# A change to a kernel

A Trainium2 kernel in raw Bass. Each change is traced through the code before it is run; then its result is given, and at the end why.

## The inputs

From the reference program:

~~~python
kernel_name = 'mk_seq_preln_d1_jaxref_r8_bb5e73'
~~~

The reference program's inputs, by name, type and shape:

~~~text
L0_attn_x: float32 [4, 1024, 128]
L0_attn_Wp: float32 [128, 128]
L0_attn_bp: float32 [128]
L0_attn_Wq: float32 [128, 128]
L0_attn_bq: float32 [128]
L0_attn_Wk: float32 [128, 128]
L0_attn_bk: float32 [128]
L0_attn_Wv: float32 [128, 128]
L0_attn_bv: float32 [128]
L0_attn_Wo: float32 [128, 128]
L0_attn_bo: float32 [128]
L0_ffn_shared_w1: float32 [512, 128]
L0_ffn_shared_b1: float32 [512]
L0_ffn_shared_w2: float32 [128, 512]
L0_ffn_shared_b2: float32 [128]
L0_ffn_router_w: float32 [8, 128]
L0_ffn_router_b: float32 [8]
L0_ffn_spec_w1: float32 [8, 512, 128]
L0_ffn_spec_b1: float32 [8, 512]
L0_ffn_spec_w2: float32 [8, 128, 512]
L0_ffn_spec_b2: float32 [8, 128]
~~~

## The kernel

This version passes the check below. Parts that the changes do not touch are left out, as marked.

~~~python
import concourse.bass as bass
from concourse import mybir
from contextlib import ExitStack
P = 128
BATCHES, SEQ, D = 4, 1024, 128
TOKENS = BATCHES * SEQ
HEADS = 16
HEAD_DIM = D // HEADS
NEIGH = 3
FF = 512
FC = FF // P
EXPERTS = 8
EPS = 1e-5
TB = SEQ // P
TILES = TOKENS // P
GROUPS = P // HEADS
GT = SEQ // GROUPS
SLOT = 512
SJ = SLOT // P
REGION = TOKENS + SLOT
PAD_ROW = EXPERTS * REGION
XG_ROWS = PAD_ROW + SLOT
ROW = D + 2
SLOT_TILES = 2 * TOKENS // SLOT + EXPERTS - 1
PAD_TOKEN = 4 * TOKENS
SH_TILES = TOKENS // SLOT
def preln_local_attention_moe(nc, x, attn_w, bo, sw1_t, sb1, sw2_t, sb2, rb,
# ... lines 28 to 30 left out
    ALU = mybir.AluOpType
    ACT = mybir.ActivationFunctionType
    X = mybir.AxisListType.X
    SCALE = float(HEAD_DIM) ** -0.5
    xg = nc.dram_tensor("rows_by_expert", (XG_ROWS, ROW), fp32, kind="Internal").ap()
    yg = nc.dram_tensor("expert_outputs", (2 * TOKENS, D), fp32, kind="Internal").ap()
    with ExitStack() as ctx:
        def sb(name, shape, dt=fp32):
            return ctx.enter_context(nc.sbuf_tensor(name, shape, dt))
        def sem(name):
            return ctx.enter_context(nc.semaphore(name))
        bank = [ctx.enter_context(nc.psum_tensor(f"bank{i}", [P, 512], fp32)) for i in range(8)]
        ident = sb("ident", [P, P])
        score_mask = sb("score_mask", [P, 2 * P - HEADS])
        expand = sb("expand", [P, GROUPS, P], fp32r)
        before = sb("before", [P, P], bf16)
# ... lines 47 to 55 left out
        def part_of(n):
            at[0] += n
            return attn_sb[:, at[0] - n:at[0]]
# ... lines 59 to 77 left out
        sb2_sb = sb("sb2_sb", [P, 1])
        raw = [sb(f"raw{i}", [P, FF]) for i in range(2)]
        sw = sb("sw", [P, 4, FF], fp32r)
        h_hi = sb("h_hi", [P, FC, SLOT], fp32r)
# ... lines 82 to 85 left out
        ARENA = 2 * SEQ + NEIGH * 512 + 3 * (SEQ + 2) + NEIGH * SEQ
        arena = sb("arena", [P, ARENA])
        at = [0]
        def piece(n):
            at[0] += n
            assert at[0] <= ARENA
            return arena[:, at[0] - n:at[0]]
# ... lines 93 to 105 left out
        yt = [piece(SLOT) for _ in range(2)]
# ... lines 107 to 152 left out
        TIN, DOWN, TOUT = 4, 5, 6
        SH_OUT = 7
# ... lines 155 to 158 left out
        W_LOADS = 16 * 3
# ... lines 160 to 189 left out
        t2_ready = sem("t2_ready")
        xt_hi_done, xt_lo_done = sem("xt_hi_done"), sem("xt_lo_done")
# ... lines 192 to 196 left out
        routed = sem("routed")
# ... lines 198 to 225 left out
        sh, ex = Phase("sh"), Phase("ex")
        block = ctx.enter_context(nc.Block())
        def chain(eng, signal):
            n = [0]
            def link(ins):
                n[0] += 1
                ins.then_inc(signal, 1)
                eng.wait_ge(signal, n[0])
            return link
        def wait(eng, signal, value):
            if not isinstance(value, int) or value > 0:
                eng.wait_ge(signal, value)
        def steady(eng, first, last, step):
            assert first % 2 == 0 and (last - first) % 2 == 1
            with eng.Fori(0, (last - first + 1) // 2) as pair:
                for par in range(2):
                    step(eng, pair * 2 + (first + par), par, pair + first // 2)
        def pipeline(eng, tiles, ahead, behind, step, done=0):
            first, last = behind + behind % 2, tiles - 1 - ahead
            if (last - first) % 2 == 0:
                last -= 1
            for i in range(done - ahead, first):
                step(eng, i, i % 2, i // 2)
            steady(eng, first, last, step)
            for i in range(last + 1, tiles + behind):
                step(eng, i, i % 2, i // 2)
        def runs(i, back, tiles):
            return not isinstance(i, int) or 0 <= i - back < tiles
        ACT_HIGH = (1, 3)
        WEIGHT_PIECES = 2 * (EXPERTS + 1)
        POOL_PRODUCTS = 1
        DVE_PIECES = (4, 4)
        PIECES_AT = [4, 6] + [0] * BATCHES
        HALF_GROUPS = GROUPS // 2
        LAST = GROUPS * (BATCHES - 1)
        def neighbours_of(buf, first, n):
            at = buf[:, first:first + n]
            return bass.AP(tensor=at.tensor, offset=at.offset, ap=[list(at.ap[0]), [1, NEIGH], [1, n]])
        def spread_at(use):
            return bank[3 + use % 2] if use < LAST else bank[(3, 4, 0, 1)[(use - LAST) % 4]]
        def weighted_at(c, half):
            return weighted if c < BATCHES - 1 or half == 0 else prod_as_weighted
        def shared_tiles(b):
            return range((b - 2) * SEQ // SLOT, (b - 1) * SEQ // SLOT) if b >= 2 else ()
        SH_FIRST_LEFT = (BATCHES - 2) * SEQ // SLOT
        SH_ROOMY = SH_FIRST_LEFT + 1
        def sh_bank(i, c):
            return bank[c % 2] if i < SH_ROOMY else bank[(0, 1, 3, 4)[c]]
        def sh_hidden(i, c):
            return raw[c % 2][:, :] if i < SH_ROOMY else h_sb[:, c, :]
        def sh_yt(i):
            return raw[0][:, :] if i < SH_ROOMY else yt[i % 2]
        def sh_chunk_before(i, c):
            return FC * i + c - (1 if i < SH_ROOMY else c if i == SH_ROOMY else 3)
        def raw_piece(n):
            if n < 2:
                src, dst = (sw1_t, sw2_t)[n], sw
                e = None
            else:
                e = (n - 2) // 2
                src, dst = (ew1_t, ew2_t)[n % 2][e], w_all[:, e]
            dst = sw[:, :, :] if e is None else w_all[:, e, :, :]
            return src, dst[:, 2 * (n % 2), :], dst[:, 2 * (n % 2) + 1, :]
# ... lines 289 to 323 left out
            def load_rows(sp, i, par, half):
                k = i + 2
                if runs(i, -2, SLOT_TILES):
                    wait(sp, ex.tin, k - 1)
                    wait(sp, ex.idx, k - 1)
                    row = sp.value_load(slot_row[0:1, bass.ds(k, 1)], min_val=0, max_val=PAD_ROW)
                    sp.dma_start(xs[par], xg[bass.ds(row, SLOT), :].rearrange("(j p) c -> p j c", p=P))\
                        .then_inc(ex.rows_in[par], 16)
            def load_tile(sp, i, par, half):
                load_weights(sp, i, par, half, 0)
                load_rows(sp, i, par, half)
                load_weights(sp, i, par, half, 1)
# ... lines 336 to 353 left out
        def _(pool):
# ... lines 355 to 361 left out
            def add_bo(b):
                pool.wait_ge(norm1, b + 1)
                pool.wait_ge(w_in, W_LOADS)
                xb = x_all[:, b * TB:(b + 1) * TB, :]
                g.tensor_tensor(xb, xb, bo_bc[:, :].unsqueeze(1).to_broadcast([P, TB, D]), ALU.add)\
                    .then_inc(bo_added, 1)
            def split_weights(n):
                _, hi, lo = raw_piece(n)
                pool.wait_ge(raw_in[n % 2], 16 * (n // 2 + 1))
                pool.wait_ge(raw_lo, n)
                g.tensor_tensor(hi, raw[n % 2][:, :], one[:, :].to_broadcast([P, FF]), ALU.mult).then_inc(raw_hi, 1)
                pool.wait_ge(raw_hi, n + 1)
                g.tensor_tensor(lo, raw[n % 2][:, :], hi.bitcast(fp32), ALU.subtract).then_inc(raw_lo, 1)
            def scale1(b):
                cols = slice(b * TB, (b + 1) * TB)
                pool.wait_ge(stat1, b + 1)
                link(g.tensor_scalar_add(rstd[:, cols], mv[:, cols, 1], EPS))
                g.tensor_tensor(rstd[:, cols], rstd[:, cols], half_neg[:, cols], ALU.pow).then_inc(pow1, 1)
            def products(b):
                pool.wait_ge(proj_out, 8 * b + 6)
                pool.wait_ge(halo_k, b + 1)
                pool.wait_ge(scores, b)
                g.tensor_tensor(prod, q_sb.unsqueeze(1).to_broadcast([P, NEIGH, SEQ]), neighbours_of(k_sb, 0, SEQ),
                                ALU.mult).then_inc(prod_done, 1)
# ... lines 386 to 405 left out
            link(g.tensor_copy(base[:, :], region_start[:, :]))
            link(g.iota(slot_no[:, :], pattern=[[1, SLOT_TILES]], base=0, channel_multiplier=0,
                        allow_small_or_imprecise_dtypes=True))
            g.memset(ends[:, :, :], 0.0).then_inc(const_ready, 1)
            for b in range(1, BATCHES):
                scale1(b)
            pieces = iter(range(sum(DVE_PIECES), WEIGHT_PIECES))
            for b in range(BATCHES + 2):
                if b < BATCHES:
                    add_bo(b)
                if POOL_PRODUCTS <= b < BATCHES:
                    products(b)
                for _ in range(PIECES_AT[b]):
                    split_weights(next(pieces))
                if b >= 2:
# ... lines 421 to 425 left out
                    pool.wait_ge(norm2, c + 1)
                    pool.wait_ge(routed, c + 1)
                    if c == BATCHES - 1:
                        link(g.memset(pad_rows, 0.0))
# ... lines 430 to 438 left out
            def put_tile(pool, i, par, half):
                k = i - 2
                if runs(i, 2, SLOT_TILES):
                    wait(pool, ex.y_out[par], (half - 1) * 16 * SJ)
                    pool.wait_ge(ex.idx, k + 1)
                    g.tensor_copy(y_row[par][:, :], y_rows[:, bass.ds(k * SJ, SJ)]).then_inc(ex.row, 1)
                    pool.wait_ge(ex.row, k + 1)
                    pool.wait_ge(ex.y, k + 1)
# ... lines 447 to 459 left out
        def _(act):
# ... lines 461 to 467 left out
            def transposed2(act, a, c):
                if 0 <= c < BATCHES:
                    for j in range(2):
                        act.wait_ge(t2_ready, 2 * c + j + 1)
                        a.activation(xt_hi[:, c * SEQ + j * 512:c * SEQ + (j + 1) * 512], bank[5 + j][:, :],
                                     ACT.Copy).then_inc(xt_hi_done, 1)
            def probs_high(act, a, c):
                if 0 <= c < BATCHES:
                    act.wait_ge(probs, c + 1)
                    wait(act, spread, GROUPS * c)
                    a.activation(p_hi[:, :, :], soft[:, :, :], ACT.Copy).then_inc(probs_hi, 1)
            def norm(b, src_tile, r, sh, dst, done):
                for t in range(TB):
                    last = a.activation(dst[:, t, 0:D], x_all[:, b * TB + t, :], ACT.Identity,
                                        bias=sh[:, src_tile + t:src_tile + t + 1],
                                        scale=r[:, src_tile + t:src_tile + t + 1])
                last.then_inc(done, 1)
            def norm1_batch(b):
                wait(act, proj_ready, 8 * (b - 1) + 2 if b else 0)
                act.wait_ge(shift1_done, b + 1)
                norm(b, b * TB, rstd, shift, xn, norm1)
            def load_function(function):
                col = warm_uses[0]
                warm_uses[0] += 1
                a.activation(warm[:, col:col + 1], mv[:, 0, 0:1], function)
            warm_uses = [0]
            def shared_gelu(i):
                for c in range(FC):
                    n = FC * i + c
                    act.wait_ge(sh.up, n + 1)
                    if i != SH_ROOMY:
                        wait(act, sh.h_lo, sh_chunk_before(i, c))
                    if c == 0 and i < SH_ROOMY:
                        act.wait_ge(raw_lo, WEIGHT_PIECES)
                        wait(act, sh.tout, i)
                    bias = sb1_sb[:, c:c + 1]
                    a.activation(sh_hidden(i, c), sh_bank(i, c)[:, :], ACT.Gelu_apprx_tanh, bias=bias)
                    wait(act, sh.down, n - FC + 1)
                    a.activation(h_hi[:, c, :], sh_bank(i, c)[:, :], ACT.Gelu_apprx_tanh, bias=bias)\
                        .then_inc(sh.gelu, 1)
            def shared_out(i):
                act.wait_ge(sh.down, FC * (i + 1))
                wait(act, sh.tout, i - 1)
                a.activation(sh_yt(i), bank[SH_OUT][:, :], ACT.Identity, bias=sb2_sb[:, 0:1]).then_inc(sh.yt, 1)
            norm1_batch(0)
            act.wait_ge(comb_ready, 1)
            a.activation(wcomb[:, :], bank[0][:, 0:3 * D], ACT.Copy).then_inc(comb_w, 1)
            def evacuate(b, j):
                act.wait_ge(proj_ready, 8 * b + j + 1)
                which = j // 2
                dst = (xnt, q_sb, k_sb[:, 1:], v_sb[b % 2][:, 1:])[which][:, (j % 2) * 512:(j % 2 + 1) * 512]
                if which == 0:
                    a.activation(dst, bank[j % 2][:, :], ACT.Copy).then_inc(proj_out, 1)
                else:
                    a.activation(dst, bank[j % 2][:, :], ACT.Identity, bias=bcomb[:, which - 1:which],
                                 scale=SCALE if which == 1 else 1.0).then_inc(proj_out, 1)
            def halo(b, buf, uses, done):
                act.wait_ge(proj_out, 8 * b + uses)
                a.activation(buf[:, 0:1], buf[:, SEQ:SEQ + 1], ACT.Copy)
                a.activation(buf[:, SEQ + 1:SEQ + 2], buf[:, 1:2], ACT.Copy).then_inc(done, 1)
            def exp_scores(c):
                act.wait_ge(shifted, c + 1)
                a.activation(soft[:, :, :], soft[:, :, :], ACT.Exp).then_inc(exps, 1)
# ... lines 531 to 560 left out
                for i in shared_tiles(b)[:1]:
                    shared_out(i)
                for i in shared_tiles(b)[1:]:
                    shared_gelu(i)
                if b >= 2:
                    load_function(ACT.Exp)
            exp_scores(BATCHES - 1)
            transposed2(act, a, BATCHES - 2)
            probs_high(act, a, BATCHES - 1)
            load_function(ACT.Gelu_apprx_tanh)
            for i in range(SH_FIRST_LEFT, SH_TILES):
                shared_out(i - 1)
                shared_gelu(i)
                if i == SH_FIRST_LEFT:
                    transposed2(act, a, BATCHES - 1)
            shared_out(SH_TILES - 1)
            def slot_act(act, i, par, half):
                ph, tiles = ex, SLOT_TILES
                if runs(i, -1, tiles):
                    k = i + 1
                    act.wait_ge(ph.tin, k + 1)
                    wait(act, ph.up, FC * (k - 1))
                    a.activation(xs_hi[1 - par], bank[TIN][:, :], ACT.Copy).then_inc(ph.xs_hi, 1)
                if runs(i, 0, tiles):
                    for c in range(FC):
                        act.wait_ge(ph.up, FC * i + c + 1)
                        wait(act, ph.h_lo, FC * (i - 1) + c + 1)
                        if c in ACT_HIGH:
                            wait(act, ph.down, FC * (i - 1) + c + 1)
                        bias = b_tile[:, bass.ds(i, 1), c:c + 1].rearrange("p a b -> p (a b)")
                        last = a.activation(h_sb[:, c, :], bank[c][:, :], ACT.Gelu_apprx_tanh, bias=bias)
                        if c in ACT_HIGH:
                            last = a.activation(h_hi[:, c, :], bank[c][:, :], ACT.Gelu_apprx_tanh, bias=bias)
                        last.then_inc(ph.gelu, 1)
                if runs(i, 2, tiles):
                    k = i - 2
                    act.wait_ge(ph.tout, k + 1)
                    wait(act, ph.y_out[par], (half - 1) * 16 * SJ)
                    a.activation(y_sb[par], bank[TOUT][:, :].rearrange("p (j d) -> p j d", j=SJ), ACT.Copy)\
                        .then_inc(ph.y, 1)
                if runs(i, 1, tiles):
                    k = i - 1
                    act.wait_ge(ph.down, FC * i)
                    wait(act, ph.tout, k - 1)
                    a.activation(yt[1 - par], bank[DOWN][:, :], ACT.Identity,
                                 bias=b_tile[:, bass.ds(k, 1), FC:FC + 1].rearrange("p a b -> p (a b)")).then_inc(ph.yt, 1)
            slot_act(act, -1, 1, -1)
            act.wait_ge(biases, FC + 1)
# ... lines 609 to 618 left out
        def _(dve):
# ... lines 620 to 630 left out
            def shift1(b):
                cols = slice(b * TB, (b + 1) * TB)
                dve.wait_ge(pow1, b + 1)
                v.scalar_tensor_tensor(shift[:, cols], mv[:, cols, 0], -1.0, rstd[:, cols], ALU.mult, ALU.mult)\
                    .then_inc(shift1_done, 1)
# ... lines 636 to 646 left out
            def softmax_shift(c):
                dve.wait_ge(scores, c + 1)
                wait(dve, probs_lo, c)
                s = scores_at.rearrange("p (n t) -> p n t", n=NEIGH)
                link(v.tensor_reduce(top[:, :], s.rearrange("p n t -> p t n"), X, ALU.max))
                v.tensor_tensor(soft[:, :, :], s, top[:, :].unsqueeze(1).to_broadcast([P, NEIGH, GT]),
                                ALU.subtract).then_inc(shifted, 1)
            def softmax(c):
                dve.wait_ge(exps, c + 1)
                link(v.tensor_reduce(inv[:, :], soft[:, :, :].rearrange("p n t -> p t n"), X, ALU.add))
                link(v.reciprocal(inv[:, :], inv[:, :]))
                v.tensor_tensor(soft[:, :, :], soft[:, :, :], inv[:, :].unsqueeze(1).to_broadcast([P, NEIGH, GT]),
                                ALU.mult).then_inc(probs, 1)
                dve.wait_ge(probs_hi, c + 1)
                v.tensor_tensor(p_lo[:, :, :], soft[:, :, :], p_hi[:, :, :].bitcast(fp32), ALU.subtract)\
                    .then_inc(probs_lo, 1)
            def products(b):
                dve.wait_ge(proj_out, 8 * b + 6)
                dve.wait_ge(halo_k, b + 1)
                wait(dve, scores, b)
                v.tensor_tensor(prod, q_sb.unsqueeze(1).to_broadcast([P, NEIGH, SEQ]), neighbours_of(k_sb, 0, SEQ),
                                ALU.mult).then_inc(prod_done, 1)
            def weigh(c, half):
                dve.wait_ge(halo_v, c + 1)
                for k in range(HALF_GROUPS):
                    use = GROUPS * c + HALF_GROUPS * half + k
                    dve.wait_ge(spread, use + 1)
                    if c < BATCHES - 1 or half == 0:
                        wait(dve, y_ready, 2 * c + half)
                    v.tensor_tensor(weighted_at(c, half)[:, :, k * GT:(k + 1) * GT],
                                    spread_at(use)[:, 0:NEIGH * GT].rearrange("p (n t) -> p n t", n=NEIGH),
                                    neighbours_of(v_sb[c % 2], (HALF_GROUPS * half + k) * GT, GT), ALU.mult)\
                        .then_inc(weighted_v, 1)
            def residual(c, j):
                dve.wait_ge(bo_added, c + 1)
                dve.wait_ge(y_ready, 2 * c + j + 1)
                part = x_all[:, c * TB + 4 * j:c * TB + 4 * j + 4, :]
                v.tensor_tensor(part, bank[5 + j][:, :].rearrange("p (t d) -> p t d", d=D), part, ALU.add)\
                    .then_inc(resid, 1)
                dve.wait_ge(resid, 2 * c + j + 1)
                for t in range(4 * j, 4 * j + 4):
                    last = v.bn_stats(st2[:, t, :], x_all[:, c * TB + t, :])
                if j == 1:
                    link(last)
                    for t in range(TB):
                        last = v.bn_aggr(mv2[:, t, :], st2[:, t, :])
                    link(last)
            def norm2_batch(c):
                link(v.tensor_scalar(rstd2[:, :], mv2[:, :, 1], EPS, None, ALU.add))
                link(v.tensor_scalar(neg_half[:, :], rstd2[:, :], -0.5, None, ALU.mult))
                link(v.tensor_single_scalar(guess[:, :], rstd2[:, :].bitcast(int32), 1, ALU.arith_shift_right))
                link(v.tensor_scalar(rstd2[:, :].bitcast(int32), guess[:, :], -1.0, float(0x5f3759df),
                                     ALU.mult, ALU.add))
                for _ in range(3):
                    link(v.tensor_tensor(square[:, :], rstd2[:, :], rstd2[:, :], ALU.mult))
                    link(v.tensor_tensor(square[:, :], square[:, :], neg_half[:, :], ALU.mult))
                    link(v.scalar_tensor_tensor(rstd2[:, :], square[:, :], 1.5, rstd2[:, :], ALU.add, ALU.mult))
                link(v.scalar_tensor_tensor(shift2[:, :], mv2[:, :, 0], -1.0, rstd2[:, :], ALU.mult, ALU.mult))
                if c >= 2:
                    dve.wait_ge(scattered[c - 2], 16 * 2 * TB)
                    dve.wait_ge(t2_ready, 2 * (c - 1))
                for t in range(TB):
                    last = v.tensor_scalar(rows[c % 2][:, t, 0:D], x_all[:, c * TB + t, :], rstd2[:, t:t + 1],
                                           shift2[:, t:t + 1], ALU.mult, ALU.add)
                last.then_inc(norm2, 1)
                dve.wait_ge(norm2, c + 1)
            def transposed2(c):
                for j in range(2):
                    dve.wait_ge(xt_hi_done, 2 * c + j + 1)
                    cols = slice(c * SEQ + j * 512, c * SEQ + (j + 1) * 512)
                    v.tensor_tensor(xt_lo[:, cols], bank[5 + j][:, :], xt_hi[:, cols].bitcast(fp32), ALU.subtract)\
                        .then_inc(xt_lo_done, 1)
            over = lambda m: m[:, :].unsqueeze(2).to_broadcast([P, TB, EXPERTS])
            by_expert = lambda m: m[:, :].unsqueeze(1).to_broadcast([P, TB, EXPERTS])
            def choose(c):
                dve.wait_ge(logits, c + 1)
                link(v.tensor_tensor(lg[:, :, :], logits_at[:, :, 0, :], by_expert(rb_bc), ALU.add))
                link(v.tensor_tensor(lg[:, :, :], logits_at[:, :, 1, :], lg[:, :, :], ALU.add))
                for best, sel in ((m1, sel1), (m2, sel2)):
                    link(v.tensor_reduce(best[:, :], lg[:, :, :], X, ALU.max))
                    link(v.tensor_tensor(cand[:, :, :], lg[:, :, :], over(best), ALU.is_ge))
                    link(v.tensor_tensor(cand[:, :, :], cand[:, :, :], by_expert(rank_weight), ALU.mult))
                    link(v.tensor_reduce(km[:, :], cand[:, :, :], X, ALU.max))
                    link(v.tensor_tensor(sel[:, :, :], cand[:, :, :], over(km), ALU.is_equal))
                    if sel is sel1:
                        if c >= 2:
                            dve.wait_ge(scattered[c - 2], 16 * 2 * TB)
                        link(v.tensor_scalar(rows[c % 2][:, :, D + 1], km[:, :], -1.0, float(EXPERTS), ALU.mult, ALU.add))
                        link(v.scalar_tensor_tensor(lg[:, :, :], sel1[:, :, :], -3.0e38, lg[:, :, :], ALU.mult, ALU.add))
                v.tensor_tensor(either[:, :, :], sel1[:, :, :], sel2[:, :, :], ALU.add).then_inc(chosen, 1)
                v.tensor_tensor(gap[:, c * TB:(c + 1) * TB], m2[:, :], m1[:, :], ALU.subtract).then_inc(gap_ready, 1)
            def place(c):
                tiles = slice(c * TB, (c + 1) * TB)
                dve.wait_ge(ranks, c + 1)
                link(v.tensor_tensor(slot_at[:, :, :], ranks_at, by_expert(base), ALU.add))
                link(v.tensor_tensor(base[:, :], counts_at, base[:, :], ALU.add))
                link(v.tensor_tensor(sel1[:, :, :], sel1[:, :, :], slot_at[:, :, :], ALU.mult))
                link(v.tensor_tensor(sel2[:, :, :], sel2[:, :, :], slot_at[:, :, :], ALU.mult))
                with nc.allow_low_precision(reason="row numbers are small integers"):
                    link(v.tensor_reduce(pos1[:, tiles], sel1[:, :, :], X, ALU.add))
                    v.tensor_reduce(pos2[:, tiles], sel2[:, :, :], X, ALU.add).then_inc(routed, 1)
                dve.wait_ge(routed, c + 1)
            def shared_split(i, chunks=range(FC)):
                for c in chunks:
                    n = FC * i + c
                    dve.wait_ge(sh.gelu, n + 1)
                    wait(dve, sh.down, n - FC + 1)
                    v.tensor_tensor(h_lo[:, c, :], sh_hidden(i, c), h_hi[:, c, :].bitcast(fp32),
                                    ALU.subtract).then_inc(sh.h_lo, 1)
            def shared_add(i):
                dve.wait_ge(sh.tout, i + 1)
                part = x_all[:, i * SJ:(i + 1) * SJ, :]
                v.tensor_tensor(part, bank[SH_OUT][:, :].rearrange("p (j d) -> p j d", j=SJ), part,
                                ALU.add).then_inc(sh.y, 1)
            def expert_ends():
                v.tensor_copy(pad_at[:, :], base[:, :]).then_inc(ends_known, 1)
            full = [P, SLOT_TILES, EXPERTS]
            def slot_tables():
                link(v.tensor_tensor(n_tiles[:, :], base[:, :], region_start[:, :], ALU.subtract))
                link(v.tensor_scalar(n_int[:, :], n_tiles[:, :], float(SLOT - 1), None, ALU.add))
                link(v.tensor_single_scalar(n_int[:, :], n_int[:, :], SLOT.bit_length() - 1, ALU.arith_shift_right))
                link(v.tensor_copy(n_tiles[:, :], n_int[:, :]))
                link(v.tensor_copy(ends[:, 0, 4:], n_int[:, :]))
                for k in range(3):
                    link(v.tensor_tensor(ends[:, k + 1, 4:], ends[:, k, 4:],
                                         ends[:, k, 4 - (1 << k):4 + EXPERTS - (1 << k)], ALU.add))
                link(v.tensor_tensor(passed, slot_no[:, :].unsqueeze(2).to_broadcast(full),
                                     ends[:, 3, 4:].unsqueeze(1).to_broadcast(full), ALU.is_ge))
                link(v.tensor_reduce(slot_expert[:, :], passed, X, ALU.add))
                link(v.tensor_tensor(passed_n, passed, n_tiles[:, :].unsqueeze(1).to_broadcast(full), ALU.mult))
                link(v.tensor_reduce(n_passed[:, :], passed_n, X, ALU.add))
                link(v.tensor_tensor(n_passed[:, :], slot_no[:, :], n_passed[:, :], ALU.subtract))
                link(v.tensor_scalar(row_of[:, :], slot_expert[:, :], float(REGION), None, ALU.mult))
                link(v.scalar_tensor_tensor(row_f[:, :], n_passed[:, :], float(SLOT), row_of[:, :],
                                            ALU.mult, ALU.add))
                link(v.tensor_scalar(slot_row[:, :], row_f[:, :], float(PAD_ROW), None, ALU.min))
                v.tensor_scalar(slot_w[:, :], slot_expert[:, :], float(EXPERTS - 1), None, ALU.min)\
                    .then_inc(tables, 1)
            def slot_biases():
                dve.wait_ge(bias_in, 16 * 3)
                link(v.tensor_tensor(passed, region_start[:, :].unsqueeze(1).to_broadcast(full),
                                     row_of[:, :].unsqueeze(2).to_broadcast(full), ALU.is_equal))
                for part in range(FC + 1):
                    link(v.tensor_tensor(passed_n, passed, b_all[:, :, part].unsqueeze(1).to_broadcast(full),
                                         ALU.mult))
                    v.tensor_reduce(b_tile[:, :, part], passed_n, X, ALU.add).then_inc(biases, 1)
                    dve.wait_ge(biases, part + 1)
            for b in range(1, BATCHES):
                shift1(b)
            def split_weights(n):
                _, hi, lo = raw_piece(n)
                dve.wait_ge(raw_in[n % 2], 16 * (n // 2 + 1))
                v.tensor_copy(hi, raw[n % 2][:, :]).then_inc(raw_hi, 1)
                dve.wait_ge(raw_hi, n + 1)
                v.tensor_tensor(lo, raw[n % 2][:, :], hi.bitcast(fp32), ALU.subtract).then_inc(raw_lo, 1)
            for b in range(BATCHES):
                if b == 0:
                    for n in range(DVE_PIECES[0]):
                        split_weights(n)
                if b >= 1:
                    softmax_shift(b - 1)
                for i in shared_tiles(b - 1)[1:]:
                    shared_split(i, (2, 3))
                if b >= 1:
                    softmax(b - 1)
                if b < POOL_PRODUCTS:
                    products(b)
                if b == 0:
                    for n in range(DVE_PIECES[0], sum(DVE_PIECES)):
                        split_weights(n)
                if b >= 2:
                    transposed2(b - 2)
                if b >= 1:
                    weigh(b - 1, 0)
                if b >= 2:
                    choose(b - 2)
                for i in shared_tiles(b - 1)[1:]:
                    shared_add(i)
                for i in shared_tiles(b)[:1]:
                    shared_split(i)
                if b >= 2:
                    place(b - 2)
                if b >= 1:
                    weigh(b - 1, 1)
                    residual(b - 1, 0)
                    residual(b - 1, 1)
                for i in shared_tiles(b)[1:]:
                    shared_split(i, (0, 1))
                if b >= 1:
                    norm2_batch(b - 1)
                for i in shared_tiles(b)[:1]:
                    shared_add(i)
            b = BATCHES - 1
            softmax_shift(b)
            shared_split(SH_FIRST_LEFT - 1, (2, 3))
            transposed2(b - 1)
            softmax(b)
            weigh(b, 0)
            weigh(b, 1)
            shared_add(SH_FIRST_LEFT - 1)
            residual(b, 0)
            choose(b - 1)
            residual(b, 1)
            place(b - 1)
            norm2_batch(b)
            shared_split(SH_FIRST_LEFT)
            transposed2(b)
            choose(b)
            shared_add(SH_FIRST_LEFT)
            place(b)
            expert_ends()
            for i in range(SH_FIRST_LEFT + 1, SH_TILES):
                shared_split(i)
                if i == SH_FIRST_LEFT + 1:
                    slot_tables()
                if i > SH_ROOMY:
                    shared_add(i - 1)
            shared_add(SH_TILES - 1)
            slot_biases()
            def slot_dve(dve, i, par, half):
                ph, tiles = ex, SLOT_TILES
                if runs(i, -1, tiles):
                    k, kpar = i + 1, 1 - par
                    dve.wait_ge(ph.rows_in[kpar], (half + par + 1) * 16)
                    v.scalar_tensor_tensor(y_rows[:, bass.ds(k * SJ, SJ)], xs[kpar][:, :, D + 1],
                                           slot_expert[:, bass.ds(k, 1)], xs[kpar][:, :, D],
                                           ALU.is_equal, ALU.add).then_inc(ph.idx, 1)
                    dve.wait_ge(ph.xs_hi, k + 1)
                    v.tensor_tensor(xs_lo[kpar], bank[TIN][:, :], xs_hi[kpar].bitcast(fp32),
                                    ALU.subtract).then_inc(ph.xs_lo, 1)
                if runs(i, 0, tiles):
                    for c in range(FC):
                        dve.wait_ge(ph.gelu, FC * i + c + 1)
                        wait(dve, ph.down, FC * (i - 1) + c + 1)
                        if c not in ACT_HIGH:
                            v.tensor_copy(h_hi[:, c, :], h_sb[:, c, :]).then_inc(ph.h_hi, 1)
                            dve.wait_ge(ph.h_hi, (FC - len(ACT_HIGH)) * i + c // 2 + 1)
                        v.tensor_tensor(h_lo[:, c, :], h_sb[:, c, :], h_hi[:, c, :].bitcast(fp32),
                                        ALU.subtract).then_inc(ph.h_lo, 1)
# ... lines 886 to 899 left out
        def _(pe):
# ... lines 901 to 906 left out
            def project(b, uses):
                for j in uses:
                    use = 8 * b + j
                    wait(pe, proj_out, use - 1)
                    wait(pe, sh.gelu, FC * sum(len(shared_tiles(o)) for o in range(b)) if j < 2 else 0)
                    to = bank[use % 2]
                    if j < 2:
                        if b == 0:
                            pe.wait_ge(comb_w if j == 0 else comb_b, 1)
                        pe.wait_ge(norm1, b + 1)
                        for t in range(4):
                            last = m.transpose(to[:, t * D:(t + 1) * D], xn[:, 4 * j + t, :], ident[:, :])
                    else:
                        if j == 2:
                            pe.wait_ge(comb_w, 1)
                            pe.wait_ge(proj_out, 8 * b + 2)
                        w = (j - 2) // 2
                        last = m.matmul(to[:, :], wcomb[:, w * D:(w + 1) * D], xnt[:, (j % 2) * 512:(j % 2 + 1) * 512],
                                        start=True, stop=True)
                    last.then_inc(proj_ready, 1)
            def score(b):
                pe.wait_ge(prod_done, b + 1)
                wait(pe, shifted, b)
                for grp in range(GROUPS):
                    off = P - HEADS - HEADS * grp
                    last = m.matmul(scores_at, score_mask[:, off:off + P], prod[:, :, grp * GT:(grp + 1) * GT],
                                    start=(grp == 0), stop=(grp == GROUPS - 1))
                last.then_inc(scores, 1)
            def spread_probs(c, half, groups=range(HALF_GROUPS)):
                pe.wait_ge(probs_lo, c + 1)
                for k in groups:
                    use = GROUPS * c + HALF_GROUPS * half + k
                    wait(pe, weighted_v, use - 1 if use < LAST else max(LAST, use - 3))
                    to = spread_at(use)[:, 0:NEIGH * GT]
                    mask = expand[:, HALF_GROUPS * half + k, :]
                    m.matmul(to, mask, p_hi[:, :, :], start=True, stop=False)
                    m.matmul(to, mask, p_lo[:, :, :], start=False, stop=True).then_inc(spread, 1)
            def out_project(c, half):
                pe.wait_ge(weighted_v, (2 * c + half + 1) * HALF_GROUPS)
                wait(pe, xt_lo_done, 2 * (c - 1) + half + 1 if c else 0)
                for t in range(4):
                    for n in range(NEIGH):
                        last = m.matmul(bank[5 + half][:, t * D:(t + 1) * D], weighted_at(c, half)[:, n, t * P:(t + 1) * P],
                                        wo_sb, start=(n == 0), stop=(n == NEIGH - 1))
                last.then_inc(y_ready, 1)
            def transpose2(c):
                pe.wait_ge(norm2, c + 1)
                pe.wait_ge(resid, 2 * (c + 1))
                for j in range(2):
                    for t in range(4):
                        last = m.transpose(bank[5 + j][:, t * D:(t + 1) * D], rows[c % 2][:, 4 * j + t, 0:D], ident[:, :])
                    last.then_inc(t2_ready, 1)
            def router(c):
                pe.wait_ge(xt_lo_done, 2 * (c + 1))
                pe.wait_ge(rw_split, 1)
                wait(pe, routed, c)
                for t in range(TB):
                    cols = slice((c * TB + t) * P, (c * TB + t + 1) * P)
                    to = logits_at[:, t, :, :]
                    m.matmul(to[:, :, :], xt_hi[:, cols], rw_parts[:, :, :], start=True, stop=False)
                    last = m.matmul(to[:, 0, :], xt_lo[:, cols], rw_parts[:, 0, :], start=False, stop=True)
                last.then_inc(logits, 1)
            def rank(c):
                pe.wait_ge(chosen, c + 1)
                to = ranks_at
                m.matmul(to, before[:, :], either[:, :, :], start=True, stop=False, skip_group_check=True)
                for back in range(1, TB):
                    m.matmul(to[:, back:, :], ones_bf[:, :], either[:, 0:TB - back, :], start=False,
                             stop=(back == TB - 1), skip_group_check=True)
                for t in range(TB):
                    last = m.matmul(counts_at, ones_bf[:, :], either[:, t, :],
                                    start=(t == 0), stop=(t == TB - 1), skip_group_check=True)
                last.then_inc(ranks, 1)
            def shared_up(i, chunks=range(FC)):
                pe.wait_ge(xt_lo_done, i + 1)
                if i == 0:
                    pe.wait_ge(raw_lo, 2)
                b = i * SLOT // SEQ + 2
                pe.wait_ge(proj_out, 8 * min(b + 1, BATCHES))
                cols = slice(i * SLOT, (i + 1) * SLOT)
                for c in chunks:
                    wait(pe, sh.gelu, sh_chunk_before(i, c))
                    to, w = sh_bank(i, c)[:, :], sw[:, :, c * P:(c + 1) * P]
                    m.matmul(to, w[:, 0, :], xt_hi[:, cols], start=True, stop=False)
                    m.matmul(to, w[:, 0, :], xt_lo[:, cols], start=False, stop=False)
                    m.matmul(to, w[:, 1, :], xt_hi[:, cols], start=False, stop=True).then_inc(sh.up, 1)
            def shared_down(i):
                wait(pe, sh.y, i)
                for c in range(FC):
                    pe.wait_ge(sh.h_lo, FC * i + c + 1)
                    to, w = bank[SH_OUT][:, :], sw[:, :, c * P:(c + 1) * P]
                    m.matmul(to, w[:, 2, :], h_hi[:, c, :], start=(c == 0), stop=False)
                    m.matmul(to, w[:, 2, :], h_lo[:, c, :], start=False, stop=False)
                    m.matmul(to, w[:, 3, :], h_hi[:, c, :], start=False, stop=(c == FC - 1)).then_inc(sh.down, 1)
            def shared_back(i):
                pe.wait_ge(sh.yt, i + 1)
                for j in range(SJ):
                    last = m.transpose(bank[SH_OUT][:, j * P:(j + 1) * P], sh_yt(i)[:, j * P:(j + 1) * P], ident[:, :])
                last.then_inc(sh.tout, 1)
            for b in range(BATCHES):
                project(b, range(8))
                if b >= 2:
                    transpose2(b - 2)
                for i in shared_tiles(b - 1)[1:]:
# ... lines 1011 to 1032 left out
                    shared_back(i)
                for i in shared_tiles(b)[1:]:
                    shared_up(i)
                score(b)
            b = BATCHES - 1
            transpose2(b - 1)
            shared_down(SH_FIRST_LEFT - 1)
            router(b - 1)
            shared_back(SH_FIRST_LEFT - 1)
            for half in range(2):
                spread_probs(b, half)
            for half in range(2):
                out_project(b, half)
            rank(b - 1)
            shared_up(SH_FIRST_LEFT)
            transpose2(b)
            shared_down(SH_FIRST_LEFT)
            router(b)
            shared_back(SH_FIRST_LEFT)
            for i in range(SH_ROOMY, SH_TILES):
                shared_up(i)
                if i == SH_ROOMY:
                    rank(b)
                else:
                    shared_back(i - 1)
                shared_down(i)
            shared_back(SH_TILES - 1)
            def slot_pe(pe, i, par, half):
                ph, tiles = ex, SLOT_TILES
                if runs(i, -1, tiles):
                    k, kpar = i + 1, 1 - par
                    pe.wait_ge(ph.rows_in[kpar], (half + par + 1) * 16)
                    wait(pe, ph.xs_lo, k)
                    for j in range(SJ):
                        last = m.transpose(bank[TIN][:, j * P:(j + 1) * P], xs[kpar][:, j, 0:D], ident[:, :])
                    last.then_inc(ph.tin, 1)
                if runs(i, 0, tiles):
                    w, hi, lo = stage[par], xs_hi[par], xs_lo[par]
                    pe.wait_ge(ph.w_in[0][par], (half + 1) * 16)
                    pe.wait_ge(ph.xs_lo, i + 1)
                    for c in range(FC):
                        wait(pe, ph.gelu, FC * (i - 1) + c + 1)
                        w_hi, w_lo = w[:, 0, c * P:(c + 1) * P], w[:, 1, c * P:(c + 1) * P]
                        m.matmul(bank[c][:, :], w_hi, hi, start=True, stop=False)
                        m.matmul(bank[c][:, :], w_hi, lo, start=False, stop=False)
                        m.matmul(bank[c][:, :], w_lo, hi, start=False, stop=True).then_inc(ph.up, 1)
                if runs(i, 2, tiles):
                    pe.wait_ge(ph.yt, i - 1)
                    wait(pe, ph.y, i - 2)
                    for j in range(SJ):
                        last = m.transpose(bank[TOUT][:, j * P:(j + 1) * P], yt[par][:, j * P:(j + 1) * P], ident[:, :])
                    last.then_inc(ph.tout, 1)
                if runs(i, 1, tiles):
                    k = i - 1
                    w = stage[1 - par]
                    pe.wait_ge(ph.w_in[1][1 - par], (half + par) * 16)
                    wait(pe, ph.yt, k)
                    for c in range(FC):
                        pe.wait_ge(ph.h_lo, FC * k + c + 1)
                        w_hi, w_lo = w[:, 2, c * P:(c + 1) * P], w[:, 3, c * P:(c + 1) * P]
                        m.matmul(bank[DOWN][:, :], w_hi, h_hi[:, c, :], start=(c == 0), stop=False)
                        m.matmul(bank[DOWN][:, :], w_hi, h_lo[:, c, :], start=False, stop=False)
                        m.matmul(bank[DOWN][:, :], w_lo, h_hi[:, c, :], start=False, stop=(c == FC - 1))\
                            .then_inc(ph.down, 1)
            pipeline(pe, SLOT_TILES, 1, 2, slot_pe)
    return nc
def kernel(**inputs):
# ... lines 1100 to 1122 left out
    for name, a in arrays.items():
        arrays[name] = a = np.ascontiguousarray(a)
        args[name] = nc.dram_tensor(name, a.shape, mybir.dt.from_np(a.dtype), kind="ExternalInput").ap()
    out = nc.dram_tensor("out", (BATCHES, SEQ, D), mybir.dt.float32, kind="ExternalOutput").ap()
# ... lines 1127 to 1130 left out
~~~

## The check

Each version is built for the chip and then run in the instruction-level simulator with its race detector on. The run must end, and the outputs must be finite and agree with the reference within bounds. A version can fail by a data race, a semaphore race, a deadlock, NaN or inf, wrong values, a read of memory that it has not written, or a refusal by the build. The simulator fills memory that was never written with NaN and refuses most reads of bytes that still belong to an earlier tile.

## Change 1, to the kernel above

~~~diff
--- before.py
+++ after.py
@@ -236,14 +236,13 @@
             if not isinstance(value, int) or value > 0:
                 eng.wait_ge(signal, value)
         def steady(eng, first, last, step):
-            assert first % 2 == 0 and (last - first) % 2 == 1
-            with eng.Fori(0, (last - first + 1) // 2) as pair:
-                for par in range(2):
-                    step(eng, pair * 2 + (first + par), par, pair + first // 2)
+            assert first % 2 == 0 and (last - first) % 4 == 3
+            with eng.Fori(0, (last - first + 1) // 4) as quad:
+                for k in range(4):
+                    step(eng, quad * 4 + (first + k), k % 2, quad * 2 + (first + k) // 2)
         def pipeline(eng, tiles, ahead, behind, step, done=0):
             first, last = behind + behind % 2, tiles - 1 - ahead
-            if (last - first) % 2 == 0:
-                last -= 1
+            last -= (last - first + 1) % 4
             for i in range(done - ahead, first):
                 step(eng, i, i % 2, i // 2)
             steady(eng, first, last, step)
@@ -254,8 +253,8 @@
         ACT_HIGH = (1, 3)
         WEIGHT_PIECES = 2 * (EXPERTS + 1)
         POOL_PRODUCTS = 1
-        DVE_PIECES = (4, 4)
-        PIECES_AT = [4, 6] + [0] * BATCHES
+        DVE_PIECES = 5
+        PIECES_AT = [3, 10] + [0] * BATCHES
         HALF_GROUPS = GROUPS // 2
         LAST = GROUPS * (BATCHES - 1)
         def neighbours_of(buf, first, n):
@@ -268,11 +267,13 @@
         def shared_tiles(b):
             return range((b - 2) * SEQ // SLOT, (b - 1) * SEQ // SLOT) if b >= 2 else ()
         SH_FIRST_LEFT = (BATCHES - 2) * SEQ // SLOT
-        SH_ROOMY = SH_FIRST_LEFT + 1
+        SH_ROOMY = SH_FIRST_LEFT
         def sh_bank(i, c):
             return bank[c % 2] if i < SH_ROOMY else bank[(0, 1, 3, 4)[c]]
         def sh_hidden(i, c):
             return raw[c % 2][:, :] if i < SH_ROOMY else h_sb[:, c, :]
+        def sh_out(i):
+            return bank[SH_OUT] if i < SH_ROOMY else bank[SH_OUT - i % 2]
         def sh_yt(i):
             return raw[0][:, :] if i < SH_ROOMY else yt[i % 2]
         def sh_chunk_before(i, c):
@@ -409,7 +410,7 @@
             g.memset(ends[:, :, :], 0.0).then_inc(const_ready, 1)
             for b in range(1, BATCHES):
                 scale1(b)
-            pieces = iter(range(sum(DVE_PIECES), WEIGHT_PIECES))
+            pieces = iter(range(DVE_PIECES, WEIGHT_PIECES))
             for b in range(BATCHES + 2):
                 if b < BATCHES:
                     add_bo(b)
@@ -501,14 +502,15 @@
                         act.wait_ge(raw_lo, WEIGHT_PIECES)
                         wait(act, sh.tout, i)
                     bias = sb1_sb[:, c:c + 1]
-                    a.activation(sh_hidden(i, c), sh_bank(i, c)[:, :], ACT.Gelu_apprx_tanh, bias=bias)
-                    wait(act, sh.down, n - FC + 1)
-                    a.activation(h_hi[:, c, :], sh_bank(i, c)[:, :], ACT.Gelu_apprx_tanh, bias=bias)\
-                        .then_inc(sh.gelu, 1)
+                    last = a.activation(sh_hidden(i, c), sh_bank(i, c)[:, :], ACT.Gelu_apprx_tanh, bias=bias)
+                    if i < SH_ROOMY or c in ACT_HIGH:
+                        wait(act, sh.down, n - FC + 1)
+                        last = a.activation(h_hi[:, c, :], sh_bank(i, c)[:, :], ACT.Gelu_apprx_tanh, bias=bias)
+                    last.then_inc(sh.gelu, 1)
             def shared_out(i):
                 act.wait_ge(sh.down, FC * (i + 1))
                 wait(act, sh.tout, i - 1)
-                a.activation(sh_yt(i), bank[SH_OUT][:, :], ACT.Identity, bias=sb2_sb[:, 0:1]).then_inc(sh.yt, 1)
+                a.activation(sh_yt(i), sh_out(i)[:, :], ACT.Identity, bias=sb2_sb[:, 0:1]).then_inc(sh.yt, 1)
             norm1_batch(0)
             act.wait_ge(comb_ready, 1)
             a.activation(wcomb[:, :], bank[0][:, 0:3 * D], ACT.Copy).then_inc(comb_w, 1)
@@ -564,15 +566,18 @@
                     shared_gelu(i)
                 if b >= 2:
                     load_function(ACT.Exp)
+            transposed2(act, a, BATCHES - 2)
             exp_scores(BATCHES - 1)
-            transposed2(act, a, BATCHES - 2)
+            shared_out(SH_FIRST_LEFT - 1)
             probs_high(act, a, BATCHES - 1)
             load_function(ACT.Gelu_apprx_tanh)
-            for i in range(SH_FIRST_LEFT, SH_TILES):
+            shared_gelu(SH_FIRST_LEFT)
+            transposed2(act, a, BATCHES - 1)
+            shared_out(SH_FIRST_LEFT)
+            shared_gelu(SH_FIRST_LEFT + 1)
+            for i in range(SH_FIRST_LEFT + 2, SH_TILES):
+                shared_gelu(i)
                 shared_out(i - 1)
-                shared_gelu(i)
-                if i == SH_FIRST_LEFT:
-                    transposed2(act, a, BATCHES - 1)
             shared_out(SH_TILES - 1)
             def slot_act(act, i, par, half):
                 ph, tiles = ex, SLOT_TILES
@@ -751,12 +756,15 @@
                     n = FC * i + c
                     dve.wait_ge(sh.gelu, n + 1)
                     wait(dve, sh.down, n - FC + 1)
+                    if i >= SH_ROOMY and c not in ACT_HIGH:
+                        v.tensor_copy(h_hi[:, c, :], sh_hidden(i, c)).then_inc(sh.h_hi, 1)
+                        dve.wait_ge(sh.h_hi, (FC - len(ACT_HIGH)) * (i - SH_ROOMY) + c // 2 + 1)
                     v.tensor_tensor(h_lo[:, c, :], sh_hidden(i, c), h_hi[:, c, :].bitcast(fp32),
                                     ALU.subtract).then_inc(sh.h_lo, 1)
             def shared_add(i):
                 dve.wait_ge(sh.tout, i + 1)
                 part = x_all[:, i * SJ:(i + 1) * SJ, :]
-                v.tensor_tensor(part, bank[SH_OUT][:, :].rearrange("p (j d) -> p j d", j=SJ), part,
+                v.tensor_tensor(part, sh_out(i)[:, :].rearrange("p (j d) -> p j d", j=SJ), part,
                                 ALU.add).then_inc(sh.y, 1)
             def expert_ends():
                 v.tensor_copy(pad_at[:, :], base[:, :]).then_inc(ends_known, 1)
@@ -800,9 +808,6 @@
                 dve.wait_ge(raw_hi, n + 1)
                 v.tensor_tensor(lo, raw[n % 2][:, :], hi.bitcast(fp32), ALU.subtract).then_inc(raw_lo, 1)
             for b in range(BATCHES):
-                if b == 0:
-                    for n in range(DVE_PIECES[0]):
-                        split_weights(n)
                 if b >= 1:
                     softmax_shift(b - 1)
                 for i in shared_tiles(b - 1)[1:]:
@@ -812,7 +817,7 @@
                 if b < POOL_PRODUCTS:
                     products(b)
                 if b == 0:
-                    for n in range(DVE_PIECES[0], sum(DVE_PIECES)):
+                    for n in range(DVE_PIECES):
                         split_weights(n)
                 if b >= 2:
                     transposed2(b - 2)
@@ -824,10 +829,11 @@
                     shared_add(i)
                 for i in shared_tiles(b)[:1]:
                     shared_split(i)
+                if b >= 1:
+                    weigh(b - 1, 1)
                 if b >= 2:
                     place(b - 2)
                 if b >= 1:
-                    weigh(b - 1, 1)
                     residual(b - 1, 0)
                     residual(b - 1, 1)
                 for i in shared_tiles(b)[1:]:
@@ -838,16 +844,16 @@
                     shared_add(i)
             b = BATCHES - 1
             softmax_shift(b)
+            transposed2(b - 1)
             shared_split(SH_FIRST_LEFT - 1, (2, 3))
-            transposed2(b - 1)
             softmax(b)
+            choose(b - 1)
             weigh(b, 0)
+            place(b - 1)
             weigh(b, 1)
             shared_add(SH_FIRST_LEFT - 1)
             residual(b, 0)
-            choose(b - 1)
             residual(b, 1)
-            place(b - 1)
             norm2_batch(b)
             shared_split(SH_FIRST_LEFT)
             transposed2(b)
@@ -855,14 +861,14 @@
             shared_add(SH_FIRST_LEFT)
             place(b)
             expert_ends()
-            for i in range(SH_FIRST_LEFT + 1, SH_TILES):
+            shared_split(SH_FIRST_LEFT + 1)
+            slot_tables()
+            for i in range(SH_FIRST_LEFT + 2, SH_TILES):
                 shared_split(i)
-                if i == SH_FIRST_LEFT + 1:
-                    slot_tables()
-                if i > SH_ROOMY:
-                    shared_add(i - 1)
+                shared_add(i - 1)
+                if i == SH_FIRST_LEFT + 2:
+                    slot_biases()
             shared_add(SH_TILES - 1)
-            slot_biases()
             def slot_dve(dve, i, par, half):
                 ph, tiles = ex, SLOT_TILES
                 if runs(i, -1, tiles):
@@ -927,6 +933,7 @@
             def score(b):
                 pe.wait_ge(prod_done, b + 1)
                 wait(pe, shifted, b)
+                wait(pe, routed, b - 1)
                 for grp in range(GROUPS):
                     off = P - HEADS - HEADS * grp
                     last = m.matmul(scores_at, score_mask[:, off:off + P], prod[:, :, grp * GT:(grp + 1) * GT],
@@ -991,17 +998,17 @@
                     m.matmul(to, w[:, 0, :], xt_lo[:, cols], start=False, stop=False)
                     m.matmul(to, w[:, 1, :], xt_hi[:, cols], start=False, stop=True).then_inc(sh.up, 1)
             def shared_down(i):
-                wait(pe, sh.y, i)
+                wait(pe, sh.y, i if i <= SH_ROOMY else i - 1)
                 for c in range(FC):
                     pe.wait_ge(sh.h_lo, FC * i + c + 1)
-                    to, w = bank[SH_OUT][:, :], sw[:, :, c * P:(c + 1) * P]
+                    to, w = sh_out(i)[:, :], sw[:, :, c * P:(c + 1) * P]
                     m.matmul(to, w[:, 2, :], h_hi[:, c, :], start=(c == 0), stop=False)
                     m.matmul(to, w[:, 2, :], h_lo[:, c, :], start=False, stop=False)
                     m.matmul(to, w[:, 3, :], h_hi[:, c, :], start=False, stop=(c == FC - 1)).then_inc(sh.down, 1)
             def shared_back(i):
                 pe.wait_ge(sh.yt, i + 1)
                 for j in range(SJ):
-                    last = m.transpose(bank[SH_OUT][:, j * P:(j + 1) * P], sh_yt(i)[:, j * P:(j + 1) * P], ident[:, :])
+                    last = m.transpose(sh_out(i)[:, j * P:(j + 1) * P], sh_yt(i)[:, j * P:(j + 1) * P], ident[:, :])
                 last.then_inc(sh.tout, 1)
             for b in range(BATCHES):
                 project(b, range(8))
@@ -1036,26 +1043,28 @@
                 score(b)
             b = BATCHES - 1
             transpose2(b - 1)
+            router(b - 1)
             shared_down(SH_FIRST_LEFT - 1)
-            router(b - 1)
             shared_back(SH_FIRST_LEFT - 1)
-            for half in range(2):
-                spread_probs(b, half)
-            for half in range(2):
-                out_project(b, half)
+            spread_probs(b, 0)
             rank(b - 1)
+            out_project(b, 0)
+            spread_probs(b, 1)
+            out_project(b, 1)
             shared_up(SH_FIRST_LEFT)
             transpose2(b)
             shared_down(SH_FIRST_LEFT)
             router(b)
             shared_back(SH_FIRST_LEFT)
-            for i in range(SH_ROOMY, SH_TILES):
+            shared_up(SH_FIRST_LEFT + 1)
+            rank(b)
+            for i in range(SH_FIRST_LEFT + 2, SH_TILES):
                 shared_up(i)
-                if i == SH_ROOMY:
-                    rank(b)
-                else:
-                    shared_back(i - 1)
-                shared_down(i)
+                shared_down(i - 1)
+                if i > SH_FIRST_LEFT + 2:
+                    shared_back(i - 2)
+            shared_back(SH_TILES - 2)
+            shared_down(SH_TILES - 1)
             shared_back(SH_TILES - 1)
             def slot_pe(pe, i, par, half):
                 ph, tiles = ex, SLOT_TILES
~~~

### Trace

1. Hunks in order.
 - `steady`/`pipeline`: `Fori` body unrolled from two steps to four, `last` trimmed by modulo 4.
 - `DVE_PIECES` (4,4) to 5, `PIECES_AT` [4,6] to [3,10]: `raw`, `raw_hi`, `raw_lo`.
 - `SH_ROOMY` 5 to 4; new `sh_out(i)`: bank 7, or bank 6 for odd tiles from tile 4.
 - Pool `pieces` starts at 5.
 - `shared_gelu`: from tile 4, only chunks 1 and 3 get `h_hi` from ACT.
 - `shared_out` reads `sh_out`.
 - ACT tail reordered.
 - `shared_split`: DVE writes `h_hi` for chunks 0 and 2, `sh.h_hi`.
 - `shared_add` reads `sh_out`.
 - DVE: first split block removed, five pieces after `products`; `weigh(b-1,1)` before `place(b-2)`; tail reordered; `slot_biases` earlier.
 - `score`: added wait on `routed`.
 - `shared_down`: `sh.y` slack of one tile; `shared_back` through `sh_out`.
 - PE tail reordered.

2. Pipeline arithmetic. SLOT_TILES = 16+7 = 23. For PE (ahead 1, behind 2): first 2, last 21, trim (20)%4 = 0, and 19%4 = 3 meets the assert. Five trips: trip 0 gives i = 2..5, trip 2 gives 10..13, trip 4 gives 18..21; the tail runs 22..24. `half` is `quad*2 + (first+k)//2`: trip 2, k=3 gives 4+2 = 6 = 13//2. With first even, par is `k % 2`. For ahead 2, behind 0: last 20, trim 21%4 = 1, last 19. Trimmed steps go to the static tail, so none is lost. The body of `load_weights` is left out; it receives the same (i, par, half) values.

3. Do the weight pieces still cover 18? DVE takes 0..4, Pool 5..7 then 8..17: 5+3+10 = 18. Pool piece 5 has `pool.wait_ge(raw_lo, n)` = 5, met by DVE's fifth piece. Is there a circular wait? DVE now splits after `products(0)`, which needs `proj_out` 6 and `halo_k`. Those come from PE and ACT, which at batch 0 need norm 1 and the combined weights, not `raw_lo`. Pool's `products(1)` precedes its ten pieces and needs `scores` 1, from `prod_done` of DVE. The `raw_lo` 18 wait in `shared_gelu(0)` comes at b = 2, past these. Closed on the printed waits; the raw loads themselves are left out.

4. The loop change puts `place(b-2)` after `weigh(b-1,1)`. Question: can `score(b)` write in the ranks' bank before `place` reads them? The new `wait(pe, routed, b - 1)` asks 1 at b=2 and 2 at b=3. `place(0)` and `place(1)` make those values in the same trip, and neither needs `score(b)`. `router(c)` keeps `wait(pe, routed, c)`. `sel1`, `sel2` are not touched between `choose` and `place`, since `weigh` uses other names. The spread waits count `probs_lo` and `weighted_v`, which `place` does not raise, so moving `place` later makes no cycle with them.

5. Tail, batch 3. PE: `transpose2(2)`, `router(2)`, `shared_down(3)`, `shared_back(3)`, `spread_probs(3,0)`, `rank(2)`, `out_project(3,0)`, and so on. `router(2)` needs `xt_lo_done` 6; ACT's `transposed2(2)` now precedes `exp_scores`, and DVE's follows `softmax_shift(3)`. So the scores are read before logits are written. `shared_down(3)` needs `h_lo` 16, from `shared_split(3,(2,3))`, before DVE's `softmax`. ACT's `shared_out(3)` waits `sh.down` 16, after `exp_scores`, so `softmax` gets `exps` without it. `spread_probs(3,0)` uses 24..27 wait for max(24, use-3) = 24. `rank(2)` needs `chosen` 3; DVE does `choose(2)` before `weigh(3,0)`. `place(2)` then needs `ranks` 3, already ahead of `out_project(3,0)` on PE. Uses 28..31 wait for 25..28, made by `weigh(3,0)`. No cycle.

6. Tile 4 now writes `h_sb` and `yt[0]` in the arena instead of `raw`. Are attention pieces still live there? `act.wait_ge(sh.up, 17)` follows PE's `out_project(3,1)`, which waited `weighted_v` 32 and whose matmuls precede `shared_up(4)` on PE. The Trainium skill states that matmuls complete in program order. So q, k, v, prod and weighted reads are all over. Tile 4's banks 3, 4, 0, 1 were last read by `weigh`, also covered by 32.

7. `h_hi` by two engines. Chunks 0, 2: DVE copies after `sh.gelu` n+1 and `sh.down` n-3. Tile 5 chunk 0: n=20, down 17 means tile 4 chunk 0 was consumed. ACT chunks 1, 3 keep `wait(act, sh.down, n - FC + 1)`. `sh.h_hi` counts: tile 4 gives 1, 2; tile 5 gives 3, 4; tile 7 gives 7, 8; the wait 2*(i-4)+c//2+1 equals each. One engine increments it. The definition of `Phase` is left out, but `ex.h_hi` is the same attribute of the same class. `h_sb` reuse: tile 5 chunk c waits `h_lo` 20+c-3 = 17+c, after DVE's read. `sh.gelu` rides the last read of the bank, and `shared_up(5)` waits 17+c. `tensor_copy` into `h_hi` rounds as the expert phase does, a legal DVE write.

8. Bank 6 for odd tiles. Tile 5's `shared_down` follows `router(3)`, which waited `xt_lo_done` 8, so `transposed2(3)` has read banks 5 and 6. `sh.y` waits: tile 4 asks 4, tile 5 asks 4, tile 6 asks 5, tile 7 asks 6. Tile 6 reuses bank 7 after `shared_add(4)` (value 5); tile 7 reuses bank 6 after `shared_add(5)` (value 6). Is the expert phase's `TOUT` = 6 safe? Its first write follows expert `h_lo`, made on DVE after `shared_add(7)`. Bank 4 (`TIN`) is written after `sh.yt` 8, which follows ACT's gelu of tile 7.

9. Deadlock walk of the last tiles. PE: up5, rank3, up6, down5, up7, down6, back5, back6, down7, back7. ACT: gelu5, gelu6, out5, gelu7, out6, out7. DVE: split5, tables, split6, add5, biases, split7, add6, add7.
 - gelu6 chunk 1 needs down 22, in down5, ahead of up7.
 - up7 needs gelu 25..28, ACT's gelu6, before out5.
 - down6 needs `h_lo` 28 (split6, before add5) and `sh.y` 5.
 - back5 needs `yt` 6 (out5); add5 needs `tout` 6 (back5).
 - gelu7 chunk 3 needs down 28; out6 needs down 28 and `tout` 5, so `yt[0]` is free.
 - back6 needs `yt` 7; down7 needs split7 and `sh.y` 6; out7 needs `tout` 6.
 Every wait is met by an earlier item elsewhere.

10. `slot_biases` now precedes split7 and waits `bias_in` 48. If the bias load waited on the end of the shared tiles this would stall; that load is left out. Of the printed reads, `row_of` and `b_all` have writers ordered by DVE links or this wait; the writer of `region_start` is left out. `passed` and `passed_n` were already written beside running shared tiles by `slot_tables`. ACT still waits `biases` FC+1. Undecided only by left-out lines.

11. Weighing. No printed line yields a fault. The riskiest new access is tile 7's `shared_down` into bank 6, closed by `wait(pe, sh.y, i if i <= SH_ROOMY else i - 1)`. Next is tile 4's `h_sb` write, closed by the `sh.up` wait behind `out_project(3,1)`. Residual doubt lies in the left-out bias load and the larger loop body. The forecast is a pass.

Verdict before the run: it passes the check (chance of passing: 82 in 100).

### Result

The version passed the check.

## Why change 1 passed

A near version failed with a data race:

~~~text
PsumBankConflict: PSUM bank conflict (core 0): Activation READ(bank6) and the earlier PE WRITE(bank6) both use PSUM bank 6, partitions 0-31, and nothing orders them: the earlier instruction is PE instruction #505 and engine Activation is only synchronized with PE instructions through #504.
Prior Instruction I-3832 :  PE Matmult wait:S[sh_h_lo]>=17 out=[dt.float32@bank6_set:[[512, 128], [1, 512]]] in=[dt.float32r@h_hi_set:[[2048, 128], [1, 512]], dt.float32r@sw_set+1024:[[2048, 128], [1, 128]]] start_tensor_calc=True stop_tensor_calc=False tile_size=(128, 128) tile_position=(0, 0) 
[cut]
~~~

From that version to this one:

~~~diff
--- before.py
+++ after.py
@@ -274,5 +274,5 @@
             return raw[c % 2][:, :] if i < SH_ROOMY else h_sb[:, c, :]
         def sh_out(i):
-            return bank[SH_OUT] if i < SH_ROOMY else bank[6 + i % 2]
+            return bank[SH_OUT] if i < SH_ROOMY else bank[SH_OUT - i % 2]
         def sh_yt(i):
             return raw[0][:, :] if i < SH_ROOMY else yt[i % 2]
~~~

The place most easily broken is bank 6 around `transpose2(b)` for batch 3. PE fills banks 5 and 6 there, then runs `shared_down(SH_FIRST_LEFT)`, and only afterwards `router(b)`, which holds `pe.wait_ge(xt_lo_done, 2 * (c + 1))` = 8. So nothing makes PE wait for `transposed2` of batch 3 to finish reading before tile 4's down-projection.

The line that keeps it right is `bank[SH_OUT - i % 2]`. Tile 4 goes to bank 7, free after `sh.y` 4. Tile 5 is the first in bank 6, and its `shared_down` comes after `router(3)`; that wait covers DVE's reads, and through `xt_hi_done` ACT's too. Tiles 6 and 7 wait for `sh.y` 5 and 6, so tiles 4 and 5 are out of their banks.

The near version had `bank[6 + i % 2]`, which sends tile 4 to bank 6. Its message shows a PE Matmult waiting `S[sh_h_lo]>=17`, which is tile 4, chunk 0, against an unordered Activation read of bank 6. That reader is likely `transposed2(3)` with j = 1: `shared_out(4)` waits for `sh.down` 20 and would be ordered.

The rule is in the message and on the Trainium skill's PSUM page: two engines on one bank and quadrant need ordering. The near version on a chip: not run.

The trace in hindsight. The forecast was right. Step 8 decided it: tile 5's `shared_down` "follows `router(3)`, which waited `xt_lo_done` 8", with `sh.y` waits of 4, 4, 5 and 6, all of which recount. It did not say that tile 4, ahead of that wait, is safe only because it keeps bank 7, and step 11 named tile 7 as the riskiest access instead.

Steps 3, 4, 6 and 10 rested partly on left-out lines: raw loads, the addresses of the score, rank and `h_sb` buffers, the bias load, and the writer of `region_start`. The pass settles the bias-load and loop-body doubts for the simulator only.

To carry over. When an accumulator is split over two PSUM banks by tile parity, find for the first tile sent to the newly borrowed bank the wait on its previous readers, and check that PE meets that wait before the write; the other parity may start on the wrong side of it.
